# A change to a kernel

A Trainium2 kernel in raw Bass for eight cores. Each change is traced through the code before it is run; then its result is given, and at the end why.

## The inputs

The reference program's inputs, by name, type and shape, before any split over the cores:

~~~text
L0_attn_hidden_states: float32 [8, 2048, 1024]
L0_attn_Wq: float32 [256, 1024]
L0_attn_Wk: float32 [256, 1024]
L0_attn_Wv: float32 [1024, 1024]
L0_attn_Wo: float32 [1024, 1024]
L0_attn_g_weight: float32 [64]
L0_ffn_W1: float32 [4096, 1024]
L0_ffn_b1: float32 [4096]
L0_ffn_W2: float32 [1024, 4096]
L0_ffn_b2: float32 [1024]
~~~

## The kernel

This version passes the check below. Parts that the changes do not touch are left out, as marked.

~~~python
import contextlib
import math
import numpy as np
import concourse.bass as bass
import concourse.mybir as mybir
from concourse.bass_utils import run_bass_kernel_spmd
F32 = mybir.dt.float32
BF16 = mybir.dt.bfloat16
AF = mybir.ActivationFunctionType
ALU = mybir.AluOpType
AX = mybir.AxisListType.X
T = 2048
D = 1024
E = 64
FF = 4096
NT = 16
KD = 8
NI = 32
NJ = 32
SC = 1.0 / math.sqrt(32.0)
BI = 4.0 / math.sqrt(32.0)
KB = 1024
SBUF_BASE = 16512
EMPTIED_BY = {"q": "D", "k": "D", "qk": "D", "qg": "A", "qv": "AD", "s": "A",
              "vk": "AD", "v": "A", "kx": "A", "q2": "A", "vv": "A", "v1": "A", "t": "A",
              "wo": "D", "th": "D"}
TH_SLOT = 26
def ln_tile(i):
    return {0: 5, 1: 6, 2: 8, 3: 9}.get(i, i + 7 if i <= 8 else None)
LN_LATE = {0: 4, 2: 7, 4: 10}
def turned_first(i):
    t = ln_tile(i - 1) if i else None
    return () if t is None else (t,)
def turned_late(i):
    return (LN_LATE[i],) if i in LN_LATE else ()
def own_unit(n):
    if 16 <= n < 28:
        return ("kx", n)
    return ("v", n) if n % 16 == 15 else ("vk", n)
def side_unit(i):
    B, ph = i // 4, i % 4
    if i < 16:
        base = 16 + 4 * (B - 1)
        if B == 0:
            return (None, None, ("qk", 1), ("qg", 1))[ph]
        return (("vv", base), ("qk", B + 1), ("qv", B + 1), ("v1", base + 3))[ph]
    elif B < 7 and ph in (1, 2):
        return (("qk", "qg")[ph - 1], B + 1)
    return None
def side_value(B):
    return 16 + 4 * (B - 2) + 2
def value_unit(n):
    if not 16 <= n < 28:
        return own_unit(n)
    m, r = divmod(n - 16, 4)
    return (("vv", n), ("vv", n - 1), ("qv", m + 2), ("v1", n))[r]
def square_unit(B):
    return ("qv" if 2 <= B <= 4 else "qg", B)
N_FIRST = 17
N_SETUP = 26
# ... lines 61 to 79 left out
UNITS = unit_table()
UID = {u: n for n, u in enumerate(UNITS)}
A_DONE = []
D_DONE = []
# ... lines 84 to 86 left out
PAIR_NO = [(n - UID[("s", 31)]) % 2 for n in range(len(UNITS))]
# ... lines 88 to 91 left out
LAST_ON_PAIR = [max([m for m in range(n) if PAIR_NO[m] == PAIR_NO[n]], default=None)
                for n in range(len(UNITS))]
LOADS = [("a1", n) for n in range(16)] + [("t1", n) for n in range(12)]
# ... lines 95 to 97 left out
LID = {x: n for n, x in enumerate(LOADS)}
STG = [n % 2 for n in range(28)] + [None] * (len(LOADS) - 28)
# ... lines 100 to 103 left out
ORD = [STG[:n + 1].count(STG[n]) for n in range(len(LOADS))]
GP_Q = {3: 1, 6: 2, 10: 3, 14: 4, 18: 5, 22: 6, 26: 7}
GP_LOADS = {8: [0, 1], 25: [16], 26: [17], 30: [18]}
# ... lines 107 to 110 left out
T_PE = 4
# ... lines 112 to 114 left out
def updates(i):
    return i + 1 if i < 15 else i
NU = 16
NG = 2 * NU
PRODUCTS = ("P1", "P7", "P5", "P6", "P2", "P4", "P3")
def up_order():
    order = []
    for g in range(NG):
        for name in PRODUCTS:
            if name not in ("P7", "P4"):
                order.append((g, name))
            elif g >= 2:
                order.append((g - 1, name))
        if g == 0:
            order += [(0, "P7"), (0, "P4")]
    return order + [(NG - 1, "P7"), (NG - 1, "P4")]
UP_NO = {x: n + 1 for n, x in enumerate(up_order())}
DOWN_NO = {}
# ... lines 133 to 138 left out
OUT = []
# ... lines 140 to 145 left out
SUMMED = [n for n in range(8, 32) if OUT[n][0] in ("C22", "C12")]
SUM_NO = {n: k + 1 for k, n in enumerate(SUMMED)}
COPY_NO = {n: k + 1 for k, n in enumerate(n for n in range(32) if n not in SUM_NO)}
def out_no(q, name):
    return 4 * q + [x[0] for x in OUT[4 * q:4 * q + 4]].index(name)
LAST_OF = {"C11": "P2", "C22": "P7", "C12": "P3", "C21": "P4"}
ROW_SUM_AT = {21: "T1", 23: "T2", 25: "T4", 27: "T3"}
SIGN_AT = {20: 0, 22: 1, 24: 2, 26: 3, 28: 4, 29: 5, 30: 6, 31: 7}
def build_program():
    nc = bass.Bass("TRN2", target_bir_lowering=False)
    x_d = nc.dram_tensor("x", [T, D], F32, kind="ExternalInput").ap()
    wqk_d = nc.dram_tensor("wqk", [2, 128, KD, 256], F32, kind="ExternalInput").ap()
    wv_d = nc.dram_tensor("wv", [2, KD, 128, 512], F32, kind="ExternalInput").ap()
    wo_d = nc.dram_tensor("wo", [KD, 2, 128, 512], F32, kind="ExternalInput").ap()
    g_d = nc.dram_tensor("g128", [128, 1], F32, kind="ExternalInput").ap()
    w1_d = nc.dram_tensor("w1r", [16, 4, 128, 512], F32, kind="ExternalInput").ap()
    b1_d = nc.dram_tensor("b1r", [128, 32], F32, kind="ExternalInput").ap()
    w2_d = nc.dram_tensor("w2r", [16, 4, 128, 512], F32, kind="ExternalInput").ap()
    b2_d = nc.dram_tensor("b2r", [1, D], F32, kind="ExternalInput").ap()
    out_d = nc.dram_tensor("out", [T, D], F32, kind="ExternalOutput").ap()
    h_scr = nc.dram_tensor("h_scr", [NJ, 128, 4, 256], BF16, kind="Internal").ap()
    def at(name, shape, dt, off_kb):
        return nc.alloc_sbuf_tensor_at(name, shape, dt,
                                       offset=SBUF_BASE + int(off_kb * KB))
# ... lines 170 to 192 left out
    hS = {"S1": at("hS1", [128, 16, 128], BF16, 200),
          "S2": at("hS2", [128, 16, 128], BF16, 184),
          "S4": at("hS4", [128, 16, 128], BF16, 32)}
    ds5 = at("ds5", [128, 512], F32, 180)
    du2 = at("du2", [128, 512], F32, 182)
    ob = at("ob", [128, 6, 512], F32, 36)
    rst = at("rst", [128, 3, D], F32, 64)
    wqk = at("wqk_sb", [128, 2, KD, 256], BF16, 76)
    wv = at("wv_sb", [128, 2, KD, 512], BF16, 84)
    xr = at("xr", [128, 4, D], F32, 60)
    xn_tm = at("xn_tm", [128, 2, D], BF16, 200)
    ident = at("ident", [128, 128], BF16, 196.25)
    hio = at("hio", [128, 8], F32, 48.25)
    htmp = at("htmp", [128, 8], F32, 48.5)
    hmask = at("hmask", [128, 8], F32, 48.75)
    wo = at("wo_sb", [128, KD, D], BF16, 100)
    yT = at("yT", [128, NT, KD, 128], BF16, 116)
    qblk = at("qblk", [128, 2, 8, 512], BF16, 148)
    qkT = at("qkT", [128, 2, 2, 512], BF16, 164)
    vk = at("vk", [128, 2, 1024], BF16, 168)
    v2 = at("v2", [128, 12, 512], BF16, 48)
    kf0 = at("kf0", [128, 2, 8, 8, 16], BF16, 172)
    kf1 = at("kf1", [128, 2, 2, 128], BF16, 176)
    qf0 = at("qf0", [128, 2, 8, 128], BF16, 177)
    Am = at("Am", [128, 2, 8, 128], BF16, 181)
    qf1 = at("qf1", [128, 2, 2, 512], BF16, 185)
    st0 = at("st0", [128, 512], BF16, 189)
    st1 = at("st1", [128, 2, 256], BF16, 190)
    ysq = at("ysq", [128, 512], BF16, 191)
    ytm = at("ytm", [128, 2, 512], BF16, 192)
    L0 = at("L0", [128, 8, 8, 16], BF16, 194)
    L1 = at("L1", [128, 8, 8], BF16, 196)
    KX = at("KX", [128, 8, 64], BF16, 196.5)
    tril05 = at("tril05", [128, 128], BF16, 197.75)
    tio = at("tio", [128, 8, 16], F32, 198)
    Ix = at("Ix", [128, 8, 25], BF16, 198.5)
    Bh = at("Bh", [128, 8], F32, 199)
    mio = at("mio", [128, 2, 4], F32, 199.25)
    mtmp = at("mtmp", [128, 4], F32, 199.5)
    m1 = at("m1", [128, 2, 4], F32, 199.75)
    C_G, C_EPS, C_BI, C_Z, C_O, C_J = 0, 1, 2, 3, 4, 12
    C_S1, C_S2, C_TH, C_T1, C_T1N, C_T2, C_T2N = 5, 6, 7, 8, 9, 10, 11
    C_A1, C_A2 = 16, 32
    C_B1 = 48
    C_ST = 80
    C_MV = 104
    C_SD = 108
    C_RC = 110
    C_SS = 112
    C_SR = 128
    C_RI = 144
    C_ONES = 256
    def cc(col, n=1):
        return consts[:, col:col + n]
    nc.const_aps.register(F32, 0.0, cc(C_Z))
    nc.const_aps.register(F32, 1.0, cc(C_O))
    pSS = nc.alloc_psum_tensor("pSS", [128, 1024], F32)
    pST = nc.alloc_psum_tensor("pST", [128, 1024], F32)
    pY = nc.alloc_psum_tensor("pY", [128, 1024], F32)
    pW = nc.alloc_psum_tensor("pW", [128, 1024], F32)
    def set_of(g):
        return (pSS, pST) if g == 0 or g % 2 else (pW, pY)
    def set_before(g):
        return {0: None, 1: 0, 2: None}.get(g, g - 2)
    def up_bank(g, name):
        v, w = set_of(g)
        return {"C11": v[:, 0:512], "C12": v[:, 512:1024],
                "C21": w[:, 0:512], "C22": w[:, 512:1024]}[name]
    def down_bank(q, name):
        v, w = (pSS, pST) if q % 2 else (pW, pY)
        return {"C11": v[:, 0:512], "C12": v[:, 512:1024],
                "C21": w[:, 0:512], "C22": w[:, 512:1024]}[name]
    def h_part(q, u, par, half):
        return hP[u // 8][:, q % 4, 2 * (u % 8) + par, half, :]
    def h_parts(q, jh, par, half):
        return hP[jh][:, q % 4, par:16:2, half, :]
    def bank(key, half=0):
        t = (pSS, pW, pY)[PAIR_NO[UID[key]]]
        return t[:, 512 * half:512 * half + 512]
    def banks(key):
        return (pSS, pW, pY)[PAIR_NO[UID[key]]][:]
    ctx = contextlib.ExitStack()
    def S(name):
        return ctx.enter_context(nc.semaphore(name))
    class Ring:
        def __init__(self, name, k):
            self.s = [S(f"{name}{n}") for n in range(k)]
        def inc(self, dma, i):
            dma.then_inc(self.s[i % len(self.s)], 16)
        def wait_done(self, e, i):
            e.wait_ge(self.s[i % len(self.s)], 16 * (i // len(self.s) + 1))
    dC = S("dC"); dB2 = S("dB2"); dX = Ring("dX", 4); dA2 = Ring("dA2", 3)
    dQK = [S("dQK0"), S("dQK1")]; dV0 = [S("dV0a"), S("dV0b")]; dV1 = [S("dV1a"), S("dV1b")]; dWO = S("dWO")
    dQS = S("dQS"); dQP = S("dQP"); dQR = S("dQR"); dYT = Ring("dYT", 2); dXC = Ring("dXC", 4)
    dRS = Ring("dRS", 3); dO = Ring("dO", 6)
    dL = [S(f"dL{n}") for n in range(6)]
    sIO = S("sIO"); gMK = S("gMK"); sMS = S("sMS"); sSU = S("sSU")
    sLB = S("sLB"); sLA = S("sLA"); sLS = S("sLS"); sLR = S("sLR"); sXN = S("sXN")
    pWU = S("pWU"); pYD = S("pYD"); pU = S("pU")
    pTH = S("pTH"); pT = S("pT"); pP = S("pP"); pD = S("pD"); pDU = S("pDU")
    aT = S("aT"); aW = S("aW"); aYS = S("aYS"); aRS = S("aRS"); aS0 = S("aS0")
    sA1 = S("sA1"); sA1D = S("sA1D"); sA2 = [S("sA2a"), S("sA2d")]; sSG = S("sSG"); sRW = S("sRW"); aG = S("aG")
    aSD = S("aSD"); aS5 = S("aS5"); aU2 = S("aU2")
    aDS = S("aDS"); aE = S("aE"); aD5 = S("aD5"); aDU = S("aDU")
    dQM = S("dQM"); dW = S("dW"); dKF = S("dKF"); dRD = S("dRD"); dRC = S("dRC")
    dNM = S("dNM"); dS1 = S("dS1"); sTR = S("sTR"); sTH = S("sTH"); sTC = S("sTC")
    sWOG = S("sWOG"); sT1 = S("sT1"); sT2 = S("sT2"); sTA = S("sTA")
    dRB = S("dRB");  dOE = S("dOE");
    dC12 = S("dC12"); dC22 = S("dC22"); sTS = S("sTS")
    sWA = S("sWA"); sWS = S("sWS"); sTW = S("sTW"); sTWA = S("sTWA"); sHA = S("sHA")
    sH = {"S1": S("sH1"), "S2": S("sH2"), "S3": S("sH3"), "S4": S("sH4")}
    dHS = [S("dHS0"), S("dHS1")]; dHL = Ring("dHL", 8)
    def load_done(e, key):
        n = LID[key]
        e.wait_ge(dL[STG[n]], 16 * ORD[n])
    def unit_filled(e, key):
        e.wait_ge(pWU, UID[key] + 1)
    def unit_emptied(e, key):
        if "A" in EMPTIED_BY[key[0]]:
            e.wait_ge(aW, A_DONE[UID[key]])
        if "D" in EMPTIED_BY[key[0]]:
            e.wait_ge(dW, D_DONE[UID[key]])
    def bank_free(e, key):
        m = LAST_ON_PAIR[UID[key]]
        if m is not None:
            unit_emptied(e, UNITS[m])
    def q_ready(e, B):
        unit_emptied(e, ("qk" if B else "q", B))
    def k_ready(e, B):
        unit_emptied(e, ("qk" if B else "k", B))
    TURN = (pW, pSS, pST, pY)
    def product(e, g, name):
        e.wait_ge(pP, UP_NO[(g, name)])
    def down_product(e, q, name):
        e.wait_ge(pD, DOWN_NO[(q, name)])
    def bank_left(e, q, name):
        n = out_no(q, name)
        if n in COPY_NO:
            e.wait_ge(aE, COPY_NO[n])
        else:
            e.wait_ge(dOE, SUM_NO[n])
    def slot_free(e, n):
        if n >= 6:
            dO.wait_done(e, n - 6)
        else:
            e.wait_ge(sT2, 16)
    def turned(e, t):
        if t < T_PE:
            e.wait_ge(aT, t + 1)
        else:
            unit_emptied(e, ("t", t))
    Q_SHARE = 4
    def values(n):
        return v2[:, n - 16, :] if 16 <= n < 28 else vk[:, n % 2, 0:512]
    def q_block(e, B, heads, done):
        q_ready(e, B)
        for h in heads:
            e.dma_start(out=qblk[16 * h:16 * h + 16, B % 2, h, :],
                        in_=qkT[16 * h:16 * h + 16, B % 2, 0, :]).then_inc(done, 16)
    def sync_stream(e):
        def x_in(t):
            dX.inc(e.dma_start(out=xr[:, t % 4, :],
                               in_=x_d[t * 128:(t + 1) * 128, :]), t)
        def x_next(t):
            e.wait_ge(sXN, t + 1)
            if t == 0:
                e.wait_ge(dQK[0], 16)
            elif t <= 2:
                e.wait_ge(dV0[t - 1], 16)
            if t + 4 < NT:
                x_in(t + 4)
        for t in range(4):
            x_in(t)
        e.dma_start(out=cc(C_G), in_=g_d).then_inc(dC, 16)
        e.dma_start(out=consts[:, C_B1:C_B1 + 32], in_=b1_d).then_inc(dC, 16)
        def q_raw(B):
            q_ready(e, B)
            for g in range(2):
                e.dma_start(out=qf1[64:128, B % 2, g, :],
                            in_=qkT[64 * g:64 * g + 64, B % 2, 0, :]).then_inc(dQR, 16)
        def y_out(i):
            e.wait_ge(dNM, i + 1)
            if i >= 2:
                dYT.wait_done(e, i - 2)
            dYT.inc(e.dma_start(
                out=yT[:, i % 16, 4 * (i // 16):4 * (i // 16) + 4, :],
                in_=ytm[:, i % 2, :].rearrange("p (b i) -> p b i", b=4, i=128),
                transpose=True), i)
        def x_copy(t):
            dXC.inc(e.dma_start(out=out_d[t * 128:(t + 1) * 128, :],
                                in_=x_d[t * 128:(t + 1) * 128, :]), t)
        for t in range(3):
            x_next(t)
        e.wait_ge(sMS, 4)
        q_raw(0)
        for t in (3, 4):
            x_next(t)
        for i in range(NI):
            if i >= 1:
                y_out(i - 1)
            if i and i in LN_LATE:
                x_next(LN_LATE[i])
            if ln_tile(i) is not None:
                x_next(ln_tile(i))
            if side_unit(i) is not None and side_unit(i)[0] == "qk":
                q_block(e, i // 4 + 1, range(8 - Q_SHARE), dQS)
                q_raw(i // 4 + 1)
            if 5 <= i < 21:
                x_copy(i - 5)
        y_out(31)
        def a2_in(n):
            if n >= 3:
                e.wait_ge(sA2[(n - 3) % 2], (n - 3) // 2 + 1)
            else:
                unit_filled(e, ("wo", 31))
            dA2.inc(e.dma_start(
                out=stg2[n % 3][:].rearrange("p (m f) -> p m f", m=4, f=512),
                in_=w2_d[n].rearrange("m p f -> p m f")), n)
        for n in range(16):
            a2_in(n)
        for n in range(26, 32):
            dO.wait_done(e, n)
    def gp_stream(e):
        e.iota(tio[:].rearrange("p a b -> p (a b)"), [[1, 128]], base=0,
               channel_multiplier=-1,
               allow_small_or_imprecise_dtypes=True).then_inc(sIO, 1)
        e.iota(hio[:], [[-16, 8]], base=0, channel_multiplier=1,
               allow_small_or_imprecise_dtypes=True).then_inc(sIO, 1)
        e.iota(mio[:, 0, :], [[-8, 4]], base=0, channel_multiplier=1,
               allow_small_or_imprecise_dtypes=True).then_inc(sIO, 1)
        e.iota(mio[:, 1, :], [[-16, 4]], base=-64, channel_multiplier=1,
               allow_small_or_imprecise_dtypes=True).then_inc(sIO, 1)
        e.wait_ge(sSU, N_FIRST)
        e.memset(m1[:], 0.0).then_inc(sMS, 1)
        e.memset(kf1[:].rearrange("p a g t -> p (a g t)"), 1.0).then_inc(sMS, 1)
        e.memset(qf1[:].rearrange("p a g t -> p (a g t)"), 1.0).then_inc(sMS, 1)
        e.memset(qblk[:, 1, :, :].rearrange("p h t -> p (h t)").bitcast(F32),
                 0.0).then_inc(sMS, 1)
        for t in range(3):
            dX.wait_done(e, t)
        e.dma_start(out=wqk[:, 0, :, :], in_=wqk_d[0]).then_inc(dQK[0], 16)
        dX.wait_done(e, 3)
        for n in range(2):
            e.dma_start(out=wv[:, 0, 4 * n:4 * n + 4, :],
                        in_=wv_d[0, 4 * n:4 * n + 4].rearrange("k p f -> p k f")
                        ).then_inc(dV0[n], 16)
        def wo_in(n):
            e.dma_start(
                out=wo[:, 2 * n:2 * n + 2, :].rearrange("p k (h f) -> p (k h) f",
                                                        h=2, f=512),
                in_=wo_d[2 * n:2 * n + 2].rearrange("k h p f -> p (k h) f")
            ).then_inc(dWO, 16)
        def load(n):
            kind, u = LOADS[n]
            before = [m for m in range(n) if STG[m] == STG[n]]
            if before:
                was, wu = LOADS[before[-1]]
                if was == "a1" and wu in A1_DVE:
                    e.wait_ge(sA1D, A1_DVE.index(wu) + 1)
                elif was == "a1":
                    e.wait_ge(sA1, A1_ACT.index(wu) + 1)
                else:
                    e.wait_ge({"t1": sT1, "t2": sT2}[was], wu + 1)
            if kind == "t2" and u < 2:
                e.wait_ge(sA2[1], 7 + u)
            if kind == "t2" and u in (8, 9):
                product(e, NG - 1, "P4")
            src = w1_d[u] if kind in ("a1", "t1") else w2_d[u]
            e.dma_start(out=stg[STG[n]][:].rearrange("p (m f) -> p m f", m=4, f=512),
                        in_=src.rearrange("m p f -> p m f")).then_inc(dL[STG[n]], 16)
        def res_out(c):
            unit_emptied(e, ("wo", 16 + c))
            dXC.wait_done(e, c)
            dRS.inc(e.dma_start(out=out_d[c * 128:(c + 1) * 128, :],
                                in_=rst[:, c % 3, :], accum_op=ALU.add), c)
        for i in range(NI):
            am = Am[:, i % 2, :, :]
            unit_emptied(e, ("s", i))
            e.affine_select(am, am, [[0, 8], [1, 128]], ALU.is_ge, 0.0, base=0,
                            channel_multiplier=-1).then_inc(gMK, 1)
            if i < 2:
                e.dma_start(out=wv[:, 1, 4 * i:4 * i + 4, :],
                            in_=wv_d[1, 4 * i:4 * i + 4].rearrange("k p f -> p k f")
                            ).then_inc(dV1[i], 16)
            if i in GP_Q:
                q_block(e, GP_Q[i], range(8 - Q_SHARE, 8), dQP)
            if i in (4, 5, 6, 10):
                wo_in({4: 0, 5: 1, 6: 2, 10: 3}[i])
            if i == 7:
                e.dma_start(out=wqk[:, 1, :, :], in_=wqk_d[1]).then_inc(dQK[1], 16)
            if i == 10:
                e.dma_start(out=b2bc[:], in_=b2_d.broadcast_to([128, D])).then_inc(dB2, 16)
            if i >= 20:
                res_out(i - 20)
            for n in GP_LOADS.get(i, []):
                load(n)
        for c in (12, 13):
            res_out(c)
        load(19)
        for c in (14, 15):
            res_out(c)
        for n in range(20, len(LOADS)):
            load(n)
        for par in range(2):
            e.wait_ge(dHS[par], 16 * NU)
        def h_back(q):
            down_product(e, q, "C22" if q < 2 else "P4")
            for jh in range(2):
                dHL.inc(e.dma_start(
                    out=hP[jh][:, q, :, :, :].rearrange("p j h t -> p j (h t)"),
                    in_=h_scr[16 * jh:16 * jh + 16, :, q, :].rearrange(
                        "j p x -> p j x")), 2 * q + jh)
        def final_out(n):
            name, t, dh = OUT[n]
            bank_left(e, n // 4, name)
            dO.inc(e.dma_start(out=out_d[t * 128:(t + 1) * 128,
                                         dh * 512:(dh + 1) * 512],
                               in_=ob[:, n % 6, :], accum_op=ALU.add), n)
        for c in (13, 14, 15):
            dRS.wait_done(e, c)
        for n in range(32):
            final_out(n)
            if n in (3, 7, 11, 15):
                h_back(n // 4)
    def vec_stream(e):
        su = [0]
        def pub(ins):
            su[0] += 1
            ins.then_inc(sSU, 1)
        def fence():
            e.wait_ge(sSU, su[0])
        def ln_a(t):
            dX.wait_done(e, t)
            s6 = C_ST + 12 * (t % 2)
            e.bn_stats(cc(s6, 6), xr[:, t % 4, 0:512]).then_inc(sLB, 1)
            e.bn_stats(cc(s6 + 6, 6), xr[:, t % 4, 512:1024]).then_inc(sLB, 1)
            e.wait_ge(sLB, 2 * t + 2)
            e.bn_aggr(cc(C_MV + 2 * (t % 2), 2), cc(s6, 12)).then_inc(sLA, 1)
        def ln_b(t):
            e.wait_ge(sLS, t + 1)
            e.reciprocal(cc(C_RC + t % 2), cc(C_SD + t % 2)).then_inc(sLR, 1)
            if t >= T_PE + 2:
                unit_filled(e, ("t", t - 2))
            elif t >= 2:
                e.wait_ge(pT, t - 1)
            e.wait_ge(sLR, t + 1)
            e.tensor_scalar(xn_tm[:, t % 2, :], xr[:, t % 4, :],
                            cc(C_MV + 2 * (t % 2)), cc(C_RC + t % 2),
                            ALU.subtract, ALU.mult).then_inc(sXN, 1)
        pub(e.memset(cc(C_EPS), 1e-5))
        pub(e.memset(cc(C_BI), BI))
        pub(e.memset(cc(C_Z), 0.0))
        pub(e.memset(cc(C_O), 1.0))
        pub(e.memset(consts[:, C_ONES:C_ONES + 128], 1.0))
        e.wait_ge(sIO, 2)
        t2 = tio[:].rearrange("p a b -> p (a b)")
        pub(e.tensor_single_scalar(ident[:], t2, 0.0, ALU.is_equal))
        pub(e.tensor_single_scalar(Ix[:, :, 0:16], tio[:], 0.0, ALU.is_equal))
        pub(e.tensor_single_scalar(Ix[:, :, 16:25], tio[:, :, 0:9], 0.0,
                                   ALU.is_equal))
        pub(e.tensor_single_scalar(htmp[:], hio[:], 0.0, ALU.is_ge))
        fence()
        pub(e.scalar_tensor_tensor(hmask[:], hio[:], 15.0, htmp[:], ALU.is_le,
                                   ALU.mult))
        pub(e.tensor_reduce(Bh[:], Ix[:, :, 0:16], AX, ALU.add))
        pub(e.tensor_copy(L0[:, :, 0, :], Ix[:, :, 0:16]))
# ... lines 559 to 580 left out
        e.wait_ge(sIO, 4)
        e.wait_ge(sMS, 1)
        pub(e.tensor_scalar(mtmp[0:32], mio[0:32, 0, :], 0.0, 1.0 / 32, ALU.is_ge,
                            ALU.mult))
        pub(e.tensor_scalar(mtmp[32:64], mio[32:64, 0, :], 32.0, 1.0 / 32, ALU.is_ge,
                            ALU.mult))
        pub(e.tensor_scalar(mtmp[64:128], mio[64:128, 1, :], 0.0, 0.25, ALU.is_ge,
                            ALU.mult))
        fence()
        pub(e.scalar_tensor_tensor(m1[0:32, 0, :], mio[0:32, 0, :], 7.0, mtmp[0:32],
                                   ALU.is_le, ALU.mult))
        pub(e.scalar_tensor_tensor(m1[32:64, 1, :], mio[32:64, 0, :], 39.0,
                                   mtmp[32:64], ALU.is_le, ALU.mult))
        pub(e.scalar_tensor_tensor(
            m1[64:128, :, :], mio[64:128, 1, :].unsqueeze(1).broadcast_to([64, 2, 4]),
            15.0, mtmp[64:128].unsqueeze(1).broadcast_to([64, 2, 4]), ALU.is_le,
            ALU.mult))
        pub(e.memset(m1[32:33, 0, :], 1.0))
        pub(e.memset(m1[0:1, 1, :], 1.0))
        pub(e.tensor_scalar(tril05[:], t2, 0.0, 0.5, ALU.is_ge, ALU.mult))
        assert su[0] == N_SETUP
        def empty_first(kind, half):
            unit_filled(e, (kind, 0))
            e.tensor_copy(qkT[:, 0, half, :], bank((kind, 0))).then_inc(dW, 1)
        def empty_qk(B):
            unit_filled(e, ("qk", B))
            e.tensor_copy(qkT[:, B % 2, :, :].rearrange("p a t -> p (a t)"),
                          banks(("qk", B))).then_inc(dW, 1)
        def empty_kx(n):
            key = own_unit(n)
            if key[0] == "vk":
                unit_filled(e, key)
                e.tensor_copy(vk[:, n % 2, 512:1024], bank(key, 1)).then_inc(dW, 1)
        def empty_v(B):
            unit_filled(e, ("qv", B))
            e.tensor_copy(values(side_value(B)), bank(("qv", B), 1)).then_inc(dW, 1)
        def features_k(i):
            b = i % 2
            key = own_unit(i)
            if key[0] == "vk":
                e.wait_ge(dW, D_DONE[UID[key]])
            else:
                unit_emptied(e, key)
            kx = vk[:, b, 512:1024].rearrange("p (h f) -> p h f", h=8, f=64)
            k16 = kx[:, :, 0:16]
            p0 = list(k16.ap[0])
            e.tensor_tensor(kf0[:, b, :, 0, :], k16, kx[:, :, 48:64], ALU.mult)
            e.tensor_tensor(
                kf0[:, b, :, 2:8:2, :],
                bass.AP(k16.tensor, k16.offset, [p0, [64, 8], [0, 3], [1, 16]]),
                bass.AP(k16.tensor, k16.offset + 2, [p0, [64, 8], [2, 3], [1, 16]]),
                ALU.mult)
            e.tensor_tensor(
                kf0[:, b, :, 1:8:2, :],
                bass.AP(k16.tensor, k16.offset, [p0, [64, 8], [0, 4], [1, 16]]),
                bass.AP(k16.tensor, k16.offset + 24, [p0, [64, 8], [2, 4], [1, 16]]),
                ALU.mult)
            o1 = kf1[:, b, :, :]
            q1 = list(o1.ap[0])
            e.tensor_tensor(
                bass.AP(o1.tensor, o1.offset, [q1, [160, 2], [8, 4], [1, 8]]),
                bass.AP(k16.tensor, k16.offset, [p0, [256, 2], [64, 4], [1, 8]]),
                bass.AP(k16.tensor, k16.offset + 8, [p0, [256, 2], [64, 4], [1, 8]]),
                ALU.mult)
            e.tensor_copy(
                bass.AP(o1.tensor, o1.offset + 64, [q1, [128, 2], [16, 4], [1, 16]]),
                bass.AP(k16.tensor, k16.offset, [p0, [256, 2], [64, 4], [1, 16]])
            ).then_inc(dKF, 1)
        def rms_and_scale(i):
            b = i % 2
            e.wait_ge(aRS, i + 1)
            ri = cc(C_RI + 8 * b, 8)
            e.reciprocal(ri, cc(C_SR + 8 * b, 8)).then_inc(dRC, 1)
            if i >= 2:
                dYT.wait_done(e, i - 2)
            e.wait_ge(dRC, i + 1)
            e.tensor_tensor(
                ytm[:, b, :].rearrange("p (h f) -> p h f", h=8, f=E),
                pY[:, 512 * b:512 * b + 512].rearrange("p (h f) -> p h f", h=8, f=E),
                ri.unsqueeze(2).broadcast_to([128, 8, E]), ALU.mult).then_inc(dNM, 1)
        def square_sums(i):
            b = i % 2
            e.wait_ge(aYS, i + 1)
            e.tensor_reduce(cc(C_SS + 8 * b, 8),
                            ysq[:].rearrange("p (h f) -> p h f", h=8, f=E),
                            AX, ALU.add).then_inc(dRD, 1)
        def empty_wo(i):
            c = i - 16
            unit_filled(e, ("wo", i))
            if c >= 3:
                dRS.wait_done(e, c - 3)
            if c == 0:
                e.wait_ge(dB2, 16)
            e.tensor_tensor(rst[:, c % 3, :], banks(("wo", i)), b2bc[:],
                            ALU.add).then_inc(dW, 1)
        def abs_sum(key, col):
            load_done(e, key)
            e.tensor_reduce(cc(col), stg[STG[LID[key]]][:], AX, ALU.add,
                            apply_absolute_value=True).then_inc(sA1D, 1)
        def sum_part(i):
            if i in A1_SLOT and A1_SLOT.index(i) in A1_DVE:
                n = A1_SLOT.index(i)
                abs_sum(("a1", n), C_A1 + n)
        def abs_sum2(n):
            dA2.wait_done(e, n)
            e.tensor_reduce(cc(C_A2 + n), stg2[n % 3][:], AX, ALU.add,
                            apply_absolute_value=True).then_inc(sA2[1], 1)
        def threshold(src, n, col):
            e.tensor_scalar(cc(C_TH), src, 1.0 / (FF * D), 1e-8, ALU.mult,
                            ALU.max).then_inc(sTH, 1)
            e.wait_ge(sTH, n + 1)
            e.tensor_scalar(cc(col), cc(C_TH), 0.5, None, ALU.mult).then_inc(sTC, 1)
            e.tensor_scalar(cc(col + 1), cc(C_TH), -0.5, None,
                            ALU.mult).then_inc(sTC, 1)
            e.wait_ge(sTC, 2 * n + 2)
        tern = [0]
        def ternary(dst, key, col, done, part=slice(0, 2048)):
            load_done(e, key)
            src = stg[STG[LID[key]]][:, part]
            dst = dst[:, part]
            e.tensor_single_scalar(dst, src, cc(col + 1), ALU.is_lt).then_inc(sTA, 1)
            tern[0] += 1
            e.wait_ge(sTA, tern[0])
            last = e.scalar_tensor_tensor(dst, src, cc(col), dst, ALU.is_gt,
                                          ALU.subtract)
            if part.stop == 2048:
                last.then_inc(done, 1)
        def ternary1(u, part=slice(0, 2048)):
            if u == 1:
                unit_filled(e, own_unit(31))
            if u == 2:
                for c in (13, 14, 15):
                    dRS.wait_done(e, c)
            if u >= 3:
                product(e, 2 * (u - 3) + 1, "P4")
            ternary(w1c[u % 3][:, 0:4, :].rearrange("p m f -> p (m f)"),
                    ("t1", u), C_T1, sT1, part)
        def sums1(u):
            w = w1c[u % 3]
            e.wait_ge(sT1, u + 1)
            e.tensor_tensor(w[:, 4, :], w[:, 2, :], w[:, 3, :], ALU.add).then_inc(sWA, 1)
            e.wait_ge(sWA, 2 * u + 1)
            e.tensor_tensor(w[:, 5, :], w[:, 4, :], w[:, 0, :],
                            ALU.subtract).then_inc(sWA, 1)
            e.tensor_tensor(w[:, 2, :], w[:, 0, :], w[:, 2, :], ALU.subtract)
            e.wait_ge(sWA, 2 * u + 2)
            e.tensor_tensor(w[:, 6, :], w[:, 1, :], w[:, 5, :],
                            ALU.subtract).then_inc(sWS, 1)
        def ternary2(u):
            load_done(e, ("t2", u))
            e.wait_ge(sSG, u + 1)
            dst = wr[u][:].rearrange("p j f -> p (j f)")
            e.scalar_tensor_tensor(dst, stg[STG[LID[("t2", u)]]][:], cc(C_T2), dst,
                                   ALU.is_gt, ALU.min).then_inc(sT2, 1)
        def row_sum(name, p):
            a, b = slice(8 * p, 8 * p + 4), slice(8 * p + 4, 8 * p + 8)
            no = {"T1": 0, "T2": 1, "T4": 2, "T3": 3}[name] + 4 * p
            if no == 0:
                for t in range(16):
                    turned(e, t)
            elif no == 4:
                unit_filled(e, own_unit(31))
            else:
                e.wait_ge(sTS, no)
            if name == "T1":
                out, x, y = tx[("T1", p)][:], xnT[:, b, 0:4, :], xnT[:, a, 0:4, :]
            elif name == "T2":
                out, x, y = tx[("T2", p)][:], xnT[:, b, 4:8, :], tx[("T1", p)][:]
            elif name == "T4":
                out, x, y = tx[("T4", p)][:], xnT[:, a, 4:8, :], tx[("T2", p)][:]
            else:
                out, x, y = xnT[:, b, 0:4, :], xnT[:, b, 4:8, :], xnT[:, b, 0:4, :]
            e.tensor_tensor(out, x, y, ALU.subtract).then_inc(sTS, 1)
        def add12(g):
            product(e, g, "P3")
            e.wait_ge(aU2, g + 1)
            b = up_bank(g, "C12")
            e.tensor_tensor(b, b, u2[:, g % 2, :], ALU.add).then_inc(dC12, 1)
        def add22(g):
            product(e, g, "P7")
            e.wait_ge(aS5, g + 1)
            m = set_before(g)
            if m is not None:
                e.wait_ge(aG, 2 * m + 2)
            e.tensor_tensor(up_bank(g, "C22"), up_bank(g, "C21"), s5[:, g % 2, :],
                            ALU.add).then_inc(dC22, 1)
        empty_first("q", 0)
# ... lines 768 to 774 left out
        for i in range(NI):
            B = i // 4
# ... lines 777 to 860 left out
                e.wait_ge(sA2[0], 8)
                e.wait_ge(sA2[1], 8)
                e.tensor_reduce(cc(C_S2), cc(C_A2, 16), AX, ALU.add).then_inc(sTR, 1)
            if g == 19:
                e.wait_ge(pTH, 1)
                threshold(up_bank(19, "C22")[:, 0:1], 1, C_T2)
            if g in SIGN_AT:
                ternary2(SIGN_AT[g])
        add22(NG - 1)
        add12(NG - 1)
        def sums2(u, name):
            t1, t2, t4 = (tw[k][:, u, :] for k in ("T1", "T2", "T4"))
            w = wr[u]
            if name == "T1":
                e.wait_ge(sT2, u + 1)
                e.tensor_tensor(t1, w[:, 1, :], w[:, 0, :], ALU.subtract).then_inc(sTWA, 1)
            elif name == "T2":
                e.wait_ge(sTWA, u + 1)
                e.tensor_tensor(t2, w[:, 3, :], t1, ALU.subtract).then_inc(sTW, 1)
            elif name == "T3":
                if u == NU - 1:
                    down_product(e, 1, "C22")
                else:
                    e.wait_ge(pDU, u + 1)
                e.tensor_tensor(w[:, 1, :], w[:, 3, :], w[:, 1, :],
                                ALU.subtract).then_inc(sTW, 1)
            else:
                e.tensor_tensor(t4, w[:, 2, :], t2, ALU.subtract).then_inc(sTW, 1)
        hs = [0]
        def own_sum(ins):
            hs[0] += 1
            ins.then_inc(sHA, 1)
        def sums_h(q, name):
            if q >= 4:
                for jh in range(2):
                    dHL.wait_done(e, 2 * (q - 4) + jh)
            if q > 2:
                down_product(e, q - 1, {"S1": "P5", "S2": "P6", "S4": "P3",
                                        "S3": "P6"}[name])
            e.wait_ge(sHA, hs[0])
            for jh in range(2):
                a11, a12 = (h_parts(q, jh, par, 0) for par in range(2))
                a21, a22 = (h_parts(q, jh, par, 1) for par in range(2))
                s1, s2, s4 = (hS[k][:, 8 * jh:8 * jh + 8, :] for k in ("S1", "S2", "S4"))
                if name == "S1":
                    ins = e.tensor_tensor(s1, a21, a22, ALU.add)
                elif name == "S2":
                    ins = e.tensor_tensor(s2, s1, a11, ALU.subtract)
                elif name == "S3":
                    ins = e.tensor_tensor(a21, a11, a21, ALU.subtract)
                else:
                    ins = e.tensor_tensor(s4, a12, s2, ALU.subtract)
                own_sum(ins)
            e.wait_ge(sHA, hs[0])
            e.sem_inc(sH[name], 1)
        done = 0
        for u in range(len(SIGN_AT), NU):
            ternary2(u)
            while done < 2 * (u - 7):
                sums2(done, "T1")
                sums2(done, "T2")
                done += 1
        for name in ("S1", "S2", "S3", "S4"):
            sums_h(2, name)
        for u in range(NU):
            sums2(u, "T4")
        for u in range(NU):
            sums2(u, "T3")
        def sum_out(n):
            q = n // 4
            name = OUT[n][0]
            down_product(e, q, LAST_OF[name])
            slot_free(e, n)
            if name == "C22":
                e.wait_ge(aD5, q - 1)
                src, kept = down_bank(q, "C21"), ds5
            else:
                e.wait_ge(aDU, q - 1)
                src, kept = down_bank(q, "C12"), du2
            e.tensor_tensor(ob[:, n % 6, :], src, kept[:], ALU.add).then_inc(dOE, 1)
        for q in range(2, 8):
            for name in ("C22", "C12"):
                sum_out(out_no(q, name))
            if q + 1 < 8:
                for name in ("S1", "S2", "S3", "S4"):
                    sums_h(q + 1, name)
    def sca_stream(e):
        e.wait_ge(sSU, 4)
        e.activation(cc(C_J), cc(C_Z), AF.Sqrt)
        def ln_sqrt(t):
            e.wait_ge(sLA, t + 1)
            e.activation(cc(C_SD + t % 2), cc(C_MV + 2 * (t % 2) + 1), AF.Sqrt,
                         bias=cc(C_EPS)).then_inc(sLS, 1)
        def empty_own(n):
            key = own_unit(n)
            unit_filled(e, key)
            if key[0] in ("vk", "v"):
                ins = e.copy(vk[:, n % 2, 0:512], bank(key))
            else:
                ins = e.copy(vk[:, n % 2, 512:1024], bank(key))
            ins.then_inc(aW, 1)
        def empty_turned(t):
            unit_filled(e, ("t", t))
            e.copy(xnT[:, t, :, :].rearrange("p k f -> p (k f)"),
                   banks(("t", t))).then_inc(aW, 1)
        def features_q(n):
            unit_filled(e, ("q2", n))
            e.activation(qf0[:, n % 2, :, :].rearrange("p h f -> p (h f)"),
                         banks(("q2", n)), AF.Square).then_inc(aW, 1)
        def empty_side(key):
            kind, n = key
            unit_filled(e, key)
            if kind == "vv":
                ins = e.copy(v2[:, n - 16:n - 14, :].rearrange("p c f -> p (c f)"),
                             banks(key))
            elif kind == "v1":
                ins = e.copy(v2[:, n - 16, :], bank(key))
            else:
                e.activation(qf1[0:32, n % 2, 0, :], bank(key)[0:32, :], AF.Square)
                ins = e.activation(qf1[32:64, n % 2, 1, :], bank(key)[32:64, :],
                                   AF.Square)
            ins.then_inc(aW, 1)
        def rms_sqrt(i):
            e.wait_ge(dRD, i + 1)
            e.activation(cc(C_SR + 8 * (i % 2), 8), cc(C_SS + 8 * (i % 2), 8), AF.Sqrt,
                         scale=1.0 / E, bias=cc(C_EPS)).then_inc(aRS, 1)
        def abs_sum(key, col, done):
            load_done(e, key)
            buf = stg[STG[LID[key]]][:]
            e.activation(buf, buf, AF.Abs, accum_out=cc(col)).then_inc(done, 1)
        def sum_part(i):
            if i in A1_SLOT and A1_SLOT.index(i) in A1_ACT:
                n = A1_SLOT.index(i)
                abs_sum(("a1", n), C_A1 + n, sA1)
        def turn_out(t):
            e.wait_ge(pT, t + 1)
            e.copy(xnT[:, t, :, :].rearrange("p k f -> p (k f)"),
                   TURN[t][:]).then_inc(aT, 1)
        ln_sqrt(0)
        for t in range(1, 4):
            ln_sqrt(t)
            turn_out(t - 1)
        turn_out(3)
        e.wait_ge(sMS, 3)
        empty_side(("qg", 0))
        for i in range(NI):
            b = i % 2
            unit_filled(e, ("s", i))
            e.activation(Am[:, b, :, :].rearrange("p h f -> p (h f)"),
                         banks(("s", i)), AF.Square, bias=cc(C_BI),
                         scale=SC).then_inc(aW, 1)
            if i in LN_LATE:
                ln_sqrt(LN_LATE[i])
            if i == 0:
                empty_own(0)
            for t in turned_first(i):
                empty_turned(t)
            if 1 <= i < 19:
                rms_sqrt(i - 1)
            if i + 1 < NI:
                empty_own(i + 1)
            if ln_tile(i) is not None:
                ln_sqrt(ln_tile(i))
            if i % 16 < 15:
                e.wait_ge(pU, updates(i))
                e.mul(st0[:], pST[:, 0:512], 1.0 / 32).then_inc(aS0, 1)
            if i >= 19:
                rms_sqrt(i - 1)
            if (i + 1) % 16 and i + 1 < NI:
                features_q(i + 1)
            for t in turned_late(i):
                empty_turned(t)
            if i >= 19:
                sum_part(i)
            e.wait_ge(pYD, i + 1)
            e.activation(ysq[:], pY[:, 512 * b:512 * b + 512],
                         AF.Square).then_inc(aYS, 1)
            if i < 19:
                sum_part(i)
            if side_unit(i) is not None and side_unit(i)[0] != "qk":
                empty_side(side_unit(i))
        def seed(g):
            product(e, g, "P1")
            if g == 2:
                unit_emptied(e, ("wo", 30))
            elif g:
                e.wait_ge(aG, 2 * set_before(g) + 2)
            e.copy(up_bank(g, "C21"), up_bank(g, "C11")).then_inc(aSD, 1)
        def keep5(g):
            product(e, g, "P5")
            if g >= 2:
                e.wait_ge(dC22, g - 1)
            e.copy(s5[:, g % 2, :], up_bank(g, "C12")).then_inc(aS5, 1)
        def keep_u2(g):
            product(e, g, "P6")
            if g >= 2:
                e.wait_ge(dC12, g - 1)
            e.copy(u2[:, g % 2, :], up_bank(g, "C21")).then_inc(aU2, 1)
# ... lines 1059 to 1075 left out
        def abs_sum2(n):
            dA2.wait_done(e, n)
            buf = stg2[n % 3][:]
            e.activation(buf, buf, AF.Abs, accum_out=cc(C_A2 + n)).then_inc(sA2[0], 1)
# ... lines 1080 to 1100 left out
        def spill(g, par):
            if g % 2:
                e.wait_ge(aG, 2 * g + 1 + par)
                e.dma_start(out=h_scr[g - 1 + par].rearrange("p k x -> p (k x)"),
                            in_=hst[:, par, :]).then_inc(dHS[par], 16)
        def copy_out(n):
            q = n // 4
            name = OUT[n][0]
            down_product(e, q, name if q < 2 else LAST_OF[name])
            slot_free(e, n)
            e.copy(ob[:, n % 6, :], down_bank(q, name)).then_inc(aE, 1)
# ... lines 1112 to 1159 left out
    def ten_stream(e):
        def proj_q_or_k(dst, B, o):
            hf, t0 = B // 4, 4 * (B % 4)
            for kd in range(KD):
                mm = e.matmul(dst, wqk[:, hf, kd, o:o + 128],
                              xnT[:, t0:t0 + 4, kd, :],
                              start=(kd == 0), stop=(kd == KD - 1))
            return mm
        def proj_v(dst, n):
            hf, c = n // 16, n % 16
            for sem in (dV0, dV1)[hf]:
                e.wait_ge(sem, 16)
            turned(e, c)
            for kd in range(KD):
                mm = e.matmul(dst, xnT[:, c, kd, :], wv[:, hf, kd, :],
                              start=(kd == 0), stop=(kd == KD - 1))
            return mm
# ... lines 1177 to 1189 left out
        def spread_q(n):
            key = ("q2", n)
            B, c4 = n // 4, n % 4
            bank_free(e, key)
            q_ready(e, B)
            for h in range(8):
                mm = e.matmul(banks(key)[:, 128 * h:128 * h + 128],
                              L0[:, h, :, :].rearrange("p o i -> p (o i)"),
                              qkT[:, B % 2, 0, 128 * c4:128 * c4 + 128],
                              start=True, stop=True)
            mm.then_inc(pWU, 1)
        def turn(dst, t):
            e.wait_ge(sXN, t + 1)
            for kd in range(KD):
                mm = e.matmul(dst[:, 128 * kd:128 * kd + 128],
                              xn_tm[:, t % 2, 128 * kd:128 * kd + 128], ident[:],
                              start=True, stop=True)
            return mm
        def turn_unit(t):
            bank_free(e, ("t", t))
            turn(banks(("t", t)), t).then_inc(pWU, 1)
        def first(kind, o):
            key = (kind, 0)
            if kind == "q":
                e.wait_ge(dQK[0], 16)
                for t in range(4):
                    turned(e, t)
            proj_q_or_k(bank(key), 0, o).then_inc(pWU, 1)
# ... lines 1218 to 1239 left out
        def scores(i):
# ... lines 1241 to 1243 left out
            if c4 == 0:
                if B == 0:
                    e.wait_ge(dQM, 8)
                else:
                    e.wait_ge(dQS, 16 * (8 - Q_SHARE) * B)
                    e.wait_ge(dQP, 16 * Q_SHARE * B)
                k_ready(e, B)
            for n in range(2):
# ... lines 1252 to 1257 left out
        def y_before(i):
# ... lines 1259 to 1268 left out
            if c4 == 0 or i % 16 == 1:
                unit_emptied(e, square_unit(B))
                e.wait_ge(dQR, 32 * (B + 1))
            e.wait_ge(aS0, updates(i - 1))
            e.wait_ge(dS1, updates(i - 1))
# ... lines 1274 to 1282 left out
        def y_within(i):
            b = i % 2
            yb = pY[:, 512 * b:512 * b + 512]
            e.wait_ge(gMK, i + 1)
            for h in range(8):
                mm = e.matmul(yb[:, E * h:E * h + E], Am[:, b, h, :],
                              values(i)[:, E * h:E * h + E], start=False, stop=True,
                              skip_group_check=True)
            mm.then_inc(pYD, 1)
# ... lines 1292 to 1306 left out
        def proj_out(i):
# ... lines 1308 to 1311 left out
            else:
                bank_free(e, key)
            dYT.wait_done(e, i)
            e.wait_ge(sWOG, KD)
            for dh in range(2):
# ... lines 1317 to 1496 left out
def kernel(L0_attn_hidden_states, L0_attn_Wq, L0_attn_Wk, L0_attn_Wv,
           L0_attn_Wo, L0_attn_g_weight, L0_ffn_W1, L0_ffn_b1, L0_ffn_W2,
           L0_ffn_b2):
    def f32(a):
        return np.asarray(a, dtype=np.float32)
    def packed(a):
        return np.ascontiguousarray(a)
# ... lines 1504 to 1509 left out
    g128 = packed(np.tile(f32(L0_attn_g_weight), 2).reshape(128, 1))
# ... lines 1511 to 1526 left out
~~~

## The check

Each version is built for the chip and then run in the instruction-level simulator with its race detector on. The run must end, and the outputs must be finite and agree with the reference within bounds. A version can fail by a data race, a semaphore race, a deadlock, NaN or inf, wrong values, a read of memory that it has not written, or a refusal by the build. The simulator fills memory that was never written with NaN and refuses most reads of bytes that still belong to an earlier tile.

## Change 1, to the kernel above

~~~diff
--- before.py
+++ after.py
@@ -283,7 +283,7 @@
             e.wait_ge(self.s[i % len(self.s)], 16 * (i // len(self.s) + 1))
     dC = S("dC"); dB2 = S("dB2"); dX = Ring("dX", 4); dA2 = Ring("dA2", 3)
     dQK = [S("dQK0"), S("dQK1")]; dV0 = [S("dV0a"), S("dV0b")]; dV1 = [S("dV1a"), S("dV1b")]; dWO = S("dWO")
-    dQS = S("dQS"); dQP = S("dQP"); dQR = S("dQR"); dYT = Ring("dYT", 2); dXC = Ring("dXC", 4)
+    dQS = S("dQS"); dQP = S("dQP"); dQR = S("dQR"); dYT = Ring("dYT", 2); dXC = Ring("dXC", 4); dXE = Ring("dXE", 4)
     dRS = Ring("dRS", 3); dO = Ring("dO", 6)
     dL = [S(f"dL{n}") for n in range(6)]
     sIO = S("sIO"); gMK = S("gMK"); sMS = S("sMS"); sSU = S("sSU")
@@ -360,6 +360,8 @@
             elif t <= 2:
                 e.wait_ge(dV0[t - 1], 16)
             if t + 4 < NT:
+                if t >= 4:
+                    dXC.wait_done(e, t - 4)
                 x_in(t + 4)
         for t in range(4):
             x_in(t)
@@ -379,7 +381,7 @@
                 in_=ytm[:, i % 2, :].rearrange("p (b i) -> p b i", b=4, i=128),
                 transpose=True), i)
         def x_copy(t):
-            dXC.inc(e.dma_start(out=out_d[t * 128:(t + 1) * 128, :],
+            dXE.inc(e.dma_start(out=out_d[t * 128:(t + 1) * 128, :],
                                 in_=x_d[t * 128:(t + 1) * 128, :]), t)
         for t in range(3):
             x_next(t)
@@ -397,8 +399,8 @@
             if side_unit(i) is not None and side_unit(i)[0] == "qk":
                 q_block(e, i // 4 + 1, range(8 - Q_SHARE), dQS)
                 q_raw(i // 4 + 1)
-            if 5 <= i < 21:
-                x_copy(i - 5)
+            if 10 <= i < 18 and i % 2 == 0:
+                x_copy((i - 10) // 2)
         y_out(31)
         def a2_in(n):
             if n >= 3:
@@ -462,7 +464,10 @@
                         in_=src.rearrange("m p f -> p m f")).then_inc(dL[STG[n]], 16)
         def res_out(c):
             unit_emptied(e, ("wo", 16 + c))
-            dXC.wait_done(e, c)
+            if c < 4:
+                dXE.wait_done(e, c)
+            else:
+                dXC.wait_done(e, c - 4)
             dRS.inc(e.dma_start(out=out_d[c * 128:(c + 1) * 128, :],
                                 in_=rst[:, c % 3, :], accum_op=ALU.add), c)
         for i in range(NI):
@@ -671,6 +676,8 @@
                 dRS.wait_done(e, c - 3)
             if c == 0:
                 e.wait_ge(dB2, 16)
+                for t in range(12, 16):
+                    dXC.wait_done(e, t - 4)
             e.tensor_tensor(rst[:, c % 3, :], banks(("wo", i)), b2bc[:],
                             ALU.add).then_inc(dW, 1)
         def abs_sum(key, col):
@@ -951,6 +958,9 @@
             e.wait_ge(sLA, t + 1)
             e.activation(cc(C_SD + t % 2), cc(C_MV + 2 * (t % 2) + 1), AF.Sqrt,
                          bias=cc(C_EPS)).then_inc(sLS, 1)
+            if t >= 4:
+                dXC.inc(e.dma_start(out=out_d[t * 128:(t + 1) * 128, :],
+                                    in_=xr[:, t % 4, :]), t - 4)
         def empty_own(n):
             key = own_unit(n)
             unit_filled(e, key)
~~~

### Trace

1. The diff by hunk.
 - Semaphores: adds `dXE`, a ring of four.
 - `x_next(t)`: for 4 <= t <= 11, adds `dXC.wait_done(e, t - 4)` before slot `t % 4` of `xr` is reloaded.
 - `x_copy`: now signals `dXE`.
 - SP loop: `x_copy` runs at i = 10, 12, 14, 16 for t = 0..3, instead of sixteen times.
 - `res_out(c)`: waits `dXE` for c < 4, and `dXC` index c - 4 otherwise.
 - `empty_wo`, c = 0: Vector waits `dXC` indices 8..11.
 - `ln_sqrt(t)`, t >= 4: the Activation queue stores `xr[:, t % 4, :]` to `out_d` rows of tile t, signalling `dXC` index t - 4.

2. Are all residual rows still written once before the accumulation? Tiles 0..3 come from `x_copy((i - 10) // 2)`: i = 10 gives 0, 12 gives 1, 14 gives 2, 16 gives 3. Tiles 4..15 come from `ln_sqrt`. `LN_LATE` gives 4, 7, 10; `ln_tile` gives 5, 6, 8, 9 for i = 0..3 and 11..15 for i = 4..8. Each tile appears once, and the prologue takes tiles 0..3 only, so all sixteen are covered.

3. Does each accumulation wait for the right copy? `res_out(2)` waits `dXE` semaphore 2 for 16, which `x_copy(2)` raises. `res_out(4)` waits `dXC` semaphore 0 for 16, which tile 4 raises. `res_out(15)` uses index 11, semaphore 3, value 48: tiles 7, 11 and 15. `final_out` still follows the `dRS` waits for 13..15.

4. Can two DMAs on one `dXC` semaphore mix their counts? Tile 8 uses index 4, semaphore 0, as tile 4 does. The store of tile 8 needs `sLA` >= 9, hence tile 8 loaded by `x_in(8)`, hence `x_next(4)`, which waited index 0. The same chain takes tile 12 behind tile 8. One DMA per semaphore is in flight, so the page on DMA's warning about two sharing a semaphore is met; each `dXE` semaphore gets one increment of 16.

5. Does the store read a loaded tile? `ln_a(t)` has `dX.wait_done(e, t)`, then two `bn_stats`, then `wait_ge(sLB, 2 * t + 2)`, then `bn_aggr` with `sLA`. Activation waits `sLA` >= t + 1 in the same function, before it issues the DMA. The source holds tile t from the load's full semaphore count. The plain F32 SBUF to HBM copy is HWDGE from Activation, which the Trainium skill's DMA page allows; shapes are [128, 1024] on both sides. `AF.Sqrt` does not touch `xr`.

6. Can the SP reload overwrite a slot still being read? First trip: `x_next(4)` waits index 0 (tile 4), then loads tile 8 into slot 0. Middle: `x_next(8)` waits index 4, semaphore 0 at 32, then loads tile 12. Last reload: `x_next(11)` waits index 7, semaphore 3 at 32, then loads tile 15. For t = 0..3 no store reads the old tile. `x_next(12)` to `x_next(15)` wait for no store, since they load nothing. The reads of tiles 12..15 therefore stay open until another engine waits for them.

7. Is a cycle added? `x_next(t)` already waits `sXN` >= t + 1, which follows `sLS` from `ln_sqrt(t)`; the store is the next item on the Activation queue and waits for nothing later. Vector's wait at `empty_wo(16)` needs the store of tile 15, issued at Activation i = 8. The `dXE` copies need no reply from GpSimd. No cycle follows.

8. Who else writes the bytes of `xr`, 60 to 76 KiB? `rst` is at 64, 12 KiB, up to 76, over slots 1..3. Its first writer, `empty_wo` with c = 0, waits indices 8..11, that is tiles 12..15; that closes `rst`. `v2` is 12 KiB from 48 and ends at 60. Slot 0, 60 to 64, is left.

9. What lies at 60 to 64? `b2bc` is filled by GpSimd at i = 10 with `e.dma_start(out=b2bc[:], in_=b2_d.broadcast_to([128, D]))`; [128, 1024] is 4 KiB if it is F32. Its address is in lines left out. Where can 4 KiB live from i = 10 to i = 31? `qblk` at 148 to `m1` near 200 is packed; `wo` and `yT` fill 100 to 148; `v2` fills 48 to 60; `wv` half 0 is still in use at i = 10. Above `xn_tm`, which ends at 204, under 4 KiB remains to 207.875. The candidates are 60 (slot 0), 76 (`wqk` half 0, last used by ("qk", 3) at i = 9) and 200 (`xn_tm`, last turned as tile 15 around i = 9). `rst` starting at 64 rather than 60 leaves a hole of exactly the size of `b2bc` if that is F32, which favours 60.

10. If `b2bc` is at 60, is its load ordered with the store of tile 12? The store is issued in `ln_sqrt(12)` at Activation i = 5 and signals `dXC` index 8, semaphore 0 at 48. GpSimd at i = 10 has waited `unit_emptied(e, ("s", 10))`, which is `aW`: Activation instructions completed, not its DMA. `aW` does cover `ln_b(12)`'s read of slot 0: the normalised tile goes through PE and `empty_turned(12)` at i = 6. It does not cover the new DMA read. The first wait on index 8 is in `empty_wo(16)`, itself after `dB2`, or in `res_out(12)`. Issue order across queues is not completion order, and the DMA page says nothing orders DMAs across engines short of the semaphore. At 60, GpSimd's write and the store's read are unordered.

11. Do other tenants matter? `stg` slots 0 and 1 are loaded from i = 8; 16 KiB fits 32 to 48, later `hS["S4"]` and `ob`, so `xr` need not be involved, though the address is unseen. `ternary1(2)` waits `dRS`, so that `w1c` follows `rst`. Vector's later writes follow its own `empty_wo` waits. PSUM is untouched.

12. Could the removed copies have ordered anything else? They only signalled `dXC`, which `res_out` waited. SP's transposes in `y_out` keep their `dYT` waits, and ordinary DMAs beside a transpose need nothing.

13. Weighing. Row coverage, counts, `xr` reload, `rst` reuse and progress all close. The riskiest access is the store of tile 12 from slot 0: the new waits cover the reload and `rst`, but no wait stands before the GpSimd load of `b2bc`. Layout arithmetic puts that buffer more likely than not on those 4 KiB, and a race there would be met by i = 10, before any value could be wrong. The unseen address leaves a sizeable chance of a pass. The forecast is a data race between the tile 12 store and the bias load.

Verdict before the run: it fails with a data race (chance of passing: 42 in 100).

### Result

The version passed the check. It also gave the right result on a Trainium2 chip.

## Why change 1 passed

A near version failed with a data race:

~~~text
RaceCondition: Single-core race (core 0)
WRITE(rst_94) without proper synchronization with prior op READ(xr_97) that updates dXC1 to 48, but this WRITE only waited on dXC1 >= 32. The prior op is SDMA packets on HWDGE queue of Activation (qActDynamicHW) engines 0,1,2,3,4,5,6,7,8,9,10,11,12,13,14,15 (#9 on engine 0).
Prior Instruction I-7107 : ACT DMACopy out=[dt.float32@out_set+1703936:[[1024, 128], [1, 1024]]] in=[dt.float32@xr_97_set+1024:[[4096, 128], [1, 1024]]] queue=qActDynamicHW mode=Copy oob_is_err=True cce_op=AluOpType.bypass single_packet=False ant_dge_precooked=True  update:S[dXC1]+=16
[cut]
~~~

From that version to this one:

~~~diff
--- before.py
+++ after.py
@@ -677,4 +677,6 @@
             if c == 0:
                 e.wait_ge(dB2, 16)
+                for t in range(12, 16):
+                    dXC.wait_done(e, t - 4)
             e.tensor_tensor(rst[:, c % 3, :], banks(("wo", i)), b2bc[:],
                             ALU.add).then_inc(dW, 1)
~~~

The weak place is the reuse of `xr` by `rst`. The printed addresses give `xr` 60 to 76 KiB and `rst` 64 to 76, so `rst[:, 0, :]` lies on `xr` slot 1, which holds tile 13 last. Its new store on the Activation queue reads that slot, and no later reload waits for it: `x_next` waits only up to index 7.

The near version's message names this pair. Output offset 1703936 is 13 * 128 * 1024, source offset 1024 is slot 1, and tile 13 is index 9, which brings `dXC1` to 48. The write to `rst` had seen only 32, the count of index 5, likely through `x_next(9)` and the load of tile 13.

`for t in range(12, 16): dXC.wait_done(e, t - 4)` now makes Vector wait for indices 8 to 11 before its first write to `rst`; index 9 is the 48 that was missing. Indices 10 and 11 close slots 2 and 3. The rule is in the Trainium skill's page on DMA: only the full completion count shows that a DMA is done.

The reload of slots is closed by `dXC.wait_done(e, t - 4)`, and the row copies by the two arms of `res_out`. The unchanged kernel had no such read of `xr`.

The trace in hindsight. Steps 9 and 13 went wrong. Step 9 says the hole at 60 "favours 60" for `b2bc`, and step 13 builds the forecast race on it, taking that place as "more likely than not". Step 10 holds as the condition that it states: at 60 no printed wait would order the bias load behind the store of tile 12. The address was assumed. Step 9 itself listed rivals of the same 4 KiB: `wqk` half 0 is 8 * 256 * 2 bytes at 76 to 80, last used by ("qk", 3) at i = 9, just before the bias load at i = 10, and `xn_tm` is 200 to 204. Timing spoke for 76 at least as strongly as the hole spoke for 60, so the printed code supported no race with the store of tile 12.

The passing version shows no such race in the simulator, and its chip result was right; where `b2bc` lies is still not printed. Step 8 had the real risk and the line that closes it, and step 6 had the open reads of tiles 12 to 15. Step 13 then let a guessed address outweigh both.

To carry over. When a store is moved to read from an on-chip buffer, list every later tenant of those bytes from the printed offsets, and check that the first writer waits for the last store's full count on each slot, also for slots that are never reloaded. An address that is only inferred supports a doubt, not a forecast of a race.
